# A change to a kernel

A Trainium2 kernel in raw Bass. Each change is traced through the code before it is run; then its result is given, and at the end why.

## The kernel

This version passes the check below. Parts that the changes do not touch are left out, as marked.

~~~python
from contextlib import ExitStack
import concourse.bass as bass
from concourse import mybir
F32 = mybir.dt.float32
I32 = mybir.dt.int32
BF16 = mybir.dt.bfloat16
U32 = mybir.dt.uint32
F32R = mybir.dt.float32r
ALU = mybir.AluOpType
ACT = mybir.ActivationFunctionType
AX = mybir.AxisListType
P = 128
# ... lines 13 to 15 left out
def build(nc, x, src, dst, gW, att_src, att_dst, g_bias, gW_res, ln1_g, ln1_b, ln2_g, ln2_b,
          f_w1, f_b1, f_w2, f_b2, Wr, br, ln_g, ln_b, W1, b1, W2, b2, out):
    N, D = x.shape
    HEADS, HD = att_src.shape
    HID = f_w1.shape[1]
    E = Wr.shape[1]
    KC = D // P
    MC = HID // P
    NT = -(-N // P)
    NB = -(-NT // 4)
# ... lines 26 to 28 left out
    GS = 8
    NG = -(-(NEB + NT - 1) // GS)
    NSTEP = NG * GS
    NK = -(-NSTEP // P)
# ... lines 33 to 38 left out
    SLOT = 2 * P
    NS = (2 * N + E * (SLOT - 1)) // SLOT
    CAP = -(-N // SLOT) * SLOT + SLOT
    XROW = D + 1 + E
    NGB = 4
    ctx = ExitStack()
    with ctx:
        pe, dve, act, pool, sp = nc.tensor, nc.vector, nc.scalar, nc.gpsimd, nc.sync
        def sem(name):
            return ctx.enter_context(nc.semaphore(name))
# ... lines 49 to 66 left out
        expert_rows = dram("expert_rows", [E * CAP + SLOT, XROW])
        step_win = dram("step_win", [NK * P, 1], I32)
        WSZ = KC * HID
        PIECE = 512
# ... lines 71 to 83 left out
        filled = keep("filled", [P, E])
# ... lines 85 to 117 left out
        assert o + 3 * D <= OH0 and KC * P == D
# ... lines 119 to 139 left out
        assert PB0 + 1600 + 4 * NK * EB + 16 <= OT0 + 2 * GT * P
# ... lines 141 to 177 left out
        fill_at = sb4("fill_at", [1, E], I32)
        filling = sb4("filling", [P, 2, XROW])
# ... lines 180 to 187 left out
        assert NG >= NGB and KC * HID * 2 <= BUF and 17 * D <= BUF and MC * 512 <= BUF
# ... lines 189 to 224 left out
        eround = sb3("expert_rounded", [P, 8 * WSZ + 4 * MC * SLOT + 4 * KC * SLOT], F32R)
# ... lines 226 to 228 left out
        ehid_hi, ehid_lo = [[cut(eround, o + (2 * s_ + i) * MC * SLOT, MC, SLOT) for i in range(2)] for s_ in range(2)]
        o += 4 * MC * SLOT
        xin_hi, xin_lo = [[cut(eround, o + (2 * s_ + i) * KC * SLOT, KC, SLOT) for i in range(2)] for s_ in range(2)]
        b2_b = cut(win_mem, 0, E, D)
        expert_mem = sb3("expert_mem", [P, 6 * XROW + 6 * D + 4 * SLOT + KC * SLOT])
        xin = [cut(expert_mem, i * 2 * XROW, 2, XROW) for i in range(3)]
        o = 6 * XROW
        yout = [cut(expert_mem, o + i * 2 * D, 2, D) for i in range(3)]
        o += 6 * D
        ehid_full = [cut(expert_mem, o + i * 2 * SLOT, 2, SLOT) for i in range(2)]
        o += 4 * SLOT
        xin_full = cut(expert_mem, o, KC, SLOT)
# ... lines 241 to 275 left out
        def nodes_sp():
# ... lines 277 to 279 left out
            for s, vec in enumerate((att_src, att_dst)):
                sp.dma_start(att[:, s, :], vec.rearrange("h d -> (h d)").unsqueeze(0).to_broadcast([P, D])).then_inc(const_loaded, 16)
# ... lines 282 to 399 left out
        def nodes_pool():
# ... lines 401 to 408 left out
            assert NS % 2 == 0
# ... lines 410 to 468 left out
        COLS = (7, 8, 10)
# ... lines 470 to 487 left out
        def prep_pool(i):
# ... lines 489 to 491 left out
            if i in GATHER_AT:
                pool.wait_ge(steps_located, 1)
                half = -(-NK // 2)
                for c in (range(half), range(half, NK))[GATHER_AT.index(i)]:
                    at = bass.IndirectOffsetOnAxis(ap=tk_i[:, c:c + 1], axis=0)
                    pool.indirect_dma_start(rows_i[:, c, :], None, dst_rows, at).then_inc(rows_gathered, 16)
                    pool.indirect_dma_start(rows_s[:, c, :].bitcast(I32), None, src_rows, at).then_inc(rows_gathered, 16)
        def prep_pe(i):
# ... lines 500 to 503 left out
            if i in COLS:
# ... lines 505 to 508 left out
                for q in range(NK * 2):
                    c, j, at = q // 2, q % 2, 2 * NK * COLS.index(i) + q
                    if at >= 2:
                        pe.wait_ge(cols_copied, at - 1)
# ... lines 513 to 515 left out
        def prep_dve(i):
# ... lines 517 to 549 left out
            if i == 9:
                wr = win_row[:, :].rearrange("o (g k) -> o g k", k=GS)
                dve.wait_ge(prep_loaded, 32)
                t = step(dve.tensor_tensor(win_delta[:, :, 1:GS], wr[:, :, 1:GS], wr[:, :, 0:1].to_broadcast([1, NG, GS - 1]), ALU.subtract))
# ... lines 554 to 588 left out
        assert NT <= NG
# ... lines 590 to 605 left out
        def load_piece(i):
# ... lines 607 to 609 left out
            at, width = q // part * whole, min(columns, PIECE)
            if i >= 2:
                sp.wait_ge(piece_low, i - 1)
            sp.dma_start(piece_full[i % 2][:, :].rearrange("p (k c) -> p k c", k=whole),
                         W_pieces[which][e][:, at:at + whole, q % part * width:(q % part + 1) * width]).then_inc(piece_loaded[i % 2], 16)
# ... lines 615 to 635 left out
        def edges_pool():
            pool.wait_ge(table_written, n_table)
            pool.wait_ge(cols_copied, 2 * NK * 3)
            for g in range(NG):
# ... lines 640 to 643 left out
                for t in range(GT):
                    k = g * GS + t // 2
                    pool.indirect_dma_start(
                        gath[g % NGB][:, t, :], None, node_table,
                        bass.IndirectOffsetOnAxis(ap=src_col[:, k, t % 2:t % 2 + 1], axis=0)).then_inc(gathered[g % NGB], 16)
        def edges_sp():
            sp.dma_start(br_b[:, :], br.unsqueeze(0).to_broadcast([P, E])).then_inc(small_loaded, 16)
# ... lines 651 to 662 left out
            sp.dma_start(bias_row[:, :], g_bias.unsqueeze(0)).then_inc(res_consts, 16)
# ... lines 664 to 669 left out
            for g in range(NG):
# ... lines 671 to 677 left out
                sp.dma_start(seg_new[g % 2][:, :], step_new[r, :].unsqueeze(1).to_broadcast([GS, HEADS, EB])).then_inc(seg_loaded[g % 2], 16)
                sp.dma_start(seg_last[g % 2][:, :], step_last[r, :].unsqueeze(1).to_broadcast([GS, HEADS, EB])).then_inc(seg_loaded[g % 2], 16)
# ... lines 680 to 707 left out
        def edges_act():
# ... lines 709 to 711 left out
            for g in range(-1, NG + 1):
# ... lines 713 to 737 left out
                if n < NG:
# ... lines 739 to 741 left out
                    act.copy(cand[:, 0, :, :, HEADS:HEADS + 1],
                             last_col[:, n * GS:(n + 1) * GS, :].rearrange("p k j -> p j k").unsqueeze(3))
# ... lines 744 to 820 left out
        def sum_step(g, k):
            at = g * GS + k
            pe.wait_ge(weighted, NM * g + piece_of(2 * k + 1) + 1)
            pe.wait_ge(oh_wide, g + 1)
            if at >= 3:
                pe.wait_ge(added, at - 2)
            for j in range(2):
                ins = pe.matmul(bank[5 + at % 3][:, 0:AGG], onehot[g % 2][:, 2 * k + j, :], gath[g % NGB][:, 2 * k + j, 0:AGG],
                                start=(j == 0), stop=(j == 1))
            ins.then_inc(summed, 1)
        def edges_dve():
            words = {}
            def window(g, k):
                if g not in words:
                    words[g] = dve.value_load(win_word[0:1, g:g + 1], min_val=0, max_val=(1 << 27) - 1)
# ... lines 836 to 838 left out
                return nc.s_assert_within(w, 0, WIN - 1, skip_runtime_bounds_check_because="a step's window is at most WIN - 1")
            def node_chain(g):
# ... lines 841 to 845 left out
                dve.tensor_tensor(newm[:, :, :], ms[:, :, 0:HEADS], absent[:, :].unsqueeze(2).to_broadcast([P, GS, HEADS]), ALU.add).then_inc(maxima_read, 1)
# ... lines 847 to 884 left out
            def messages(g, m):
# ... lines 886 to 889 left out
                dve.tensor_tensor(rows_, rows_, wgt[:, r, :].unsqueeze(3).to_broadcast([P, end - first_, HEADS, HC]), ALU.mult).then_inc(weighted, 1)
# ... lines 891 to 894 left out
            for g in range(-1, NG + 1):
                n = g + 1
                if g >= 0:
                    small = node_chain(g) if g < NG else iter(())
                    next(small, None)
                    for k in range(GS if g >= 1 else 0):
                        p, at = g - 1, (g - 1) * GS + k
# ... lines 902 to 908 left out
                        if at:
                            dve.wait_ge(added, at)
                        t_scaled = step(dve.tensor_tensor(acc_h, acc_h, scale[:, k, :].unsqueeze(2).to_broadcast([P, HEADS, HC]), ALU.mult))
                        next(small, None)
                        dve.wait_ge(dve_step, t_scaled)
                        dve.wait_ge(summed, at + 1)
                        dve.tensor_tensor(acc, acc, bank[5 + at % 3][:, 0:AGG], ALU.add).then_inc(added, 1)
# ... lines 916 to 922 left out
                    dve.wait_ge(seg_loaded[n % 2], 32 * (n // 2 + 1))
                    if n >= 1:
                        dve.wait_ge(cand_turned, n)
                    dve.tensor_tensor_scan(seg_max[:, :], seg_new[n % 2][:, :], b_asrc[0:HEADS * GS, 0:EB], -BIG, ALU.add, ALU.max).then_inc(scanned, 1)
                    dve.wait_ge(scanned, n + 1)
                    dve.tensor_tensor(seg_max[:, :], seg_max[:, :], seg_last[n % 2][:, :], ALU.mult).then_inc(masked, 1)
                if 0 <= g < NG:
                    gb = gath[g % NGB]
                    ev = b_edge[:, 0:16 * GT].rearrange("p (t c) -> p t c", c=16)
                    dve.wait_ge(edge_vals, g + 1)
                    dve.wait_ge(gathered[g % NGB], 16 * GT * (g // NGB + 1))
                    if g >= 1:
                        dve.wait_ge(weights_ready, g)
                    t = step(dve.tensor_tensor(score[:, :, :], gb[:, :, AGG:ROW], ev[:, :, 0:HEADS], ALU.add))
                    dve.wait_ge(dve_step, t)
                    t = step(dve.scalar_tensor_tensor(score[:, :, :], score[:, :, :], SLOPE, score[:, :, :], ALU.mult, ALU.max))
                    dve.wait_ge(dve_step, t)
                    dve.tensor_tensor(score[:, :, :], score[:, :, :], ev[:, :, HEADS:16], ALU.subtract).then_inc(scored, 1)
                if n < NG:
                    values = b_cand[:, EB:EB + P].rearrange("p (j k h) -> p j k h", j=2, k=GS)
                    dve.wait_ge(cand_high, n + 1)
                    dve.tensor_tensor(cand_rest[:, :, :, :], values, cand[:, 0, :, :, 0:HEADS], ALU.subtract).then_inc(cand_left, 1)
                if 0 <= g < NG:
                    messages(g, 0)
                if n < NG:
                    dve.wait_ge(cand_middle, n + 1)
                    dve.tensor_tensor(cand[:, 2, :, :, 0:HEADS], cand_rest[:, :, :, :], cand[:, 1, :, :, 0:HEADS], ALU.subtract).then_inc(cand_split, 1)
                if 0 <= g < NG:
                    messages(g, 1)
                    messages(g, 2)
        w1_loaded, w2_loaded, layer_vectors = sem("w1_loaded"), sem("w2_loaded"), sem("layer_vectors")
        layer_pool, layer_dve = sem("layer_pool"), sem("layer_dve")
        res_loaded, rows_loaded, x1_written, dispatched = (
            [sem(f"{n}{i}") for i in range(2)] for n in ("res_loaded", "rows_loaded", "x1_written", "dispatched"))
        tail2_cleared = sem("tail2_cleared")
        m_stats, m_root, m_scaled, z_stats, z_root, z_scaled = (
            sem(n) for n in ("m_stats", "m_root", "m_scaled", "z_stats", "z_root", "z_scaled"))
        res_used, merged, out_turned, outT_ready, out_split, base_ready = (
            sem(n) for n in ("res_used", "merged", "out_turned", "outT_ready", "out_split", "base_ready"))
        hid_made, hid_ready, hid_low, ff_made, x1_ready = (
            sem(n) for n in ("hid_made", "hid_ready", "hid_low", "ff_made", "x1_ready"))
        z_ready, z_used, z_turned, zT_ready = sem("z_ready"), sem("z_used"), sem("z_turned"), sem("zT_ready")
        logits_made, logits_read, probs_shifted, probs_ready = (
# ... lines 966 to 972 stand in the diff
        def is_batch(b):
            return 0 <= b < NB
        END_TILES = NT - 4 * (NB - 2)
        batch_sizes = [4] * (NB - 2) + [END_TILES - END_TILES // 2, END_TILES // 2]
        def batch_tiles(b):
# ... lines 978 to 983 stand in the diff
            return eng.tensor_tensor(lo, full, hi.bitcast(F32), ALU.subtract)
        def split_product(out_ap, stationary, moving, start, stop):
            (s_hi, s_lo), (m_hi, m_lo) = stationary, moving
            pe.matmul(out_ap, s_hi, m_lo, start=start, stop=False)
            pe.matmul(out_ap, s_lo, m_hi, start=False, stop=False)
            return pe.matmul(out_ap, s_hi, m_hi, start=False, stop=stop)
        def x1_stored(eng, b):
            eng.wait_ge(x1_written[b % 2], 16 * (b // 2 + 1))
        def layer_sp():
            pieces_stored(sp, N_PIECES)
            sp.wait_ge(summed, GS * (NG - 3))
            for i, to in enumerate((fw1_hi, fw1_lo)):
                sp.dma_start(to.rearrange("p a b -> p (a b)").bitcast(F32), split_w[E, 0, i, :, :]).then_inc(w1_loaded, 16)
            sp.wait_ge(summed, GS * (NG - 2))
            for i, to in enumerate((fw2_hi, fw2_lo)):
                sp.dma_start(to.rearrange("p a b -> p (a b)").bitcast(F32), split_w[E, 1, i, :, :]).then_inc(w2_loaded, 16)
            sp.wait_ge(summed, GS * (NG - 1))
            sp.dma_start(g2_row, ln2_g.unsqueeze(0).to_broadcast([P, D])).then_inc(layer_vectors, 16)
            for b in range(2):
                load_residual(b)
                load_rows(b)
            sp.wait_ge(added, GS * NG)
            sp.dma_start(cst, f_b2.unsqueeze(0).to_broadcast([P, D])).then_inc(layer_vectors, 16)
            sp.dma_start(ln2_b_row, ln2_b.unsqueeze(0).to_broadcast([P, D])).then_inc(layer_vectors, 16)
            sp.wait_ge(filling_ready, 1)
            sp.dma_start(out[NT * P:, :].rearrange("(p i) c -> p i c", i=2), filling[:, :, 0:D]).then_inc(filled_sp, 16)
            sp.dma_start(expert_rows[E * CAP:, :].rearrange("(p i) c -> p i c", i=2), filling[:, :, :]).then_inc(filled_sp, 16)
            for b in range(-2, NB):
                if 2 <= b + 4 < NB:
                    load_residual(b + 4)
                if 2 <= b + 2 < NB:
                    load_rows(b + 2)
                if b >= 0:
# ... lines 1017 to 1022 stand in the diff
                sp.wait_ge(res_used, b - 1)
            if b == 0:
                sp.wait_ge(residual_written[0], 16 * ((NT + 1) // 2))
                sp.wait_ge(residual_written[1], 16 * (NT // 2))
            sp.dma_start(res_in[i][:, 0:n, :], residual[batch_rows(b), :].rearrange("(t p) d -> p t d", p=P)).then_inc(res_loaded[i], 16)
        def load_rows(b):
            n, i = batch_tiles(b), b % 2
            if b >= 2:
                sp.wait_ge(base_ready, b - 1)
            if b < NB - 1:
                sp.dma_start(x_in[i][:, 0:n, :], x[batch_rows(b), :].rearrange("(t p) d -> p t d", p=P)).then_inc(rows_loaded[i], 16)
                return
            sp.wait_ge(tail2_cleared, 1)
            if n > 1:
                sp.dma_start(x_in[i][:, 0:n - 1, :], x[tiles_before(b) * P:(NT - 1) * P, :].rearrange("(t p) d -> p t d", p=P)).then_inc(rows_loaded[i], 16)
            sp.dma_start(x_in[i][0:last_rows, n - 1, :], x[(NT - 1) * P:N, :]).then_inc(rows_loaded[i], 16)
        def row_loads(b):
            return 16 * (b // 2 + 1) + (16 if b == NB - 1 and batch_tiles(b) > 1 else 0)
        def layer_act():
            act.wait_ge(small_loaded, 16 * n_small)
            act.wait_ge(added, GS * NG)
            pieces_stored(act, N_PIECES)
            for b in range(-2, NB + 1):
                for m in range(MC):
                    if is_batch(b):
                        gelus(b, m)
                    if is_batch(b - 1):
                        if m == z_at(b)[0]:
                            norm_z(b - 1)
                        if m == z_at(b)[2]:
                            copy_zT(b - 1)
                if is_batch(b + 1):
                    scale_outT(b + 1)
                if is_batch(b - 1):
                    act.wait_ge(probs_shifted, b)
                    p = prob[:, 0:batch_tiles(b - 1), :]
                    act.activation(p, p, ACT.Exp).then_inc(probs_ready, 1)
                if is_batch(b + 2):
                    norm_merged(b + 2)
                if is_batch(b - 1):
                    norm_rows(b - 1)
        def gelus(b, m):
            n = batch_tiles(b)
            if m == 0 and b >= 1:
                act.wait_ge(ff_made, tiles_before(b))
# ... lines 1068 to 1073 left out
        def norm_z(b):
            act.wait_ge(z_scaled, b + 1)
            act.wait_ge(x1_ready, tiles_before(b + 1))
# ... lines 1077 to 1092 left out
                act.wait_ge(hid_made, MC * (b - 1))
            if b >= 1:
                act.wait_ge(out_split, KC * b)
            for k in range(KC):
                act.wait_ge(out_turned, KC * b + k + 1)
                for d in (outT_full[:, k, 0:n * P], out_hi[i][:, k, 0:n * P]):
                    ins = act.activation(d, bank[k][:, 0:n * P], ACT.Identity, scale=g2[:, 0, k:k + 1], bias=g2[:, 1, k:k + 1])
                ins.then_inc(outT_ready, 1)
        def norm_merged(b):
            _, _, rstd = norm_bufs[0]
            act.wait_ge(m_scaled, b + 1)
            for j in range(batch_tiles(b)):
                r = rows[b % 4][:, j, :]
                ins = act.activation(r, r, ACT.Identity, scale=rstd[:, j:j + 1], bias=m_nm[:, j:j + 1])
            ins.then_inc(merged, 1)
        def norm_rows(b):
            for j in range(batch_tiles(b)):
                ins = act.activation(win[:, tiles_before(b) + j, 0:D], rows[b % 4][:, j, :], ACT.Identity,
                                     scale=z_rs[:, 1, j:j + 1], bias=z_nm[:, 1, j:j + 1])
            ins.then_inc(z_used, 1)
        def layer_pool_program():
            pool.wait_ge(added, GS * NG)
            pieces_stored(pool, N_PIECES)
            pool.memset(tri[:, :], 1.0).then_inc(layer_pool, 1)
            pool.memset(valid[:, :], 1.0).then_inc(layer_pool, 1)
            pool.iota(ids[:, :], pattern=[[P, NT]], base=0, channel_multiplier=1).then_inc(layer_pool, 1)
            pool.wait_ge(layer_pool, 2)
            pool.affine_select(out=tri[:, :], in_=tri[:, :], compare_op=ALU.is_gt, fill=0.0,
                               base=0, pattern=[[1, P]], channel_multiplier=-1).then_inc(layer_pool, 1)
            pool.affine_select(out=valid[:, :], in_=valid[:, :], compare_op=ALU.is_gt, fill=0.0,
                               base=last_rows, pattern=[[0, 1]], channel_multiplier=-1).then_inc(layer_pool, 1)
            for b in range(-2, NB + 2):
                if is_batch(b - 1):
                    n = batch_tiles(b - 1)
                    pool.wait_ge(z_stats, 2 * b)
                    pool.tensor_tensor(z_rs[:, :, 0:n], z_arg[:, :, 0:n],
                                       neg_half[:, 0:2 * n].rearrange("p (s t) -> p s t", s=2), ALU.pow).then_inc(z_root, 1)
                if is_batch(b + 2):
                    pool.wait_ge(m_stats, b + 3)
                    inverse_root(batch_tiles(b + 2), 0).then_inc(m_root, 1)
                if is_batch(b - 2):
                    dispatch(b - 2)
        def dispatch(b):
# ... lines 1136 to 1141 stand in the diff
                for s_ in range(2):
                    pool.indirect_dma_start(
                        expert_rows, bass.IndirectOffsetOnAxis(ap=pos[0:r, b % 2, j, s_:s_ + 1], axis=0),
                        win[0:r, w, 0:XROW], None).then_inc(dispatched[b % 2], 16)
        def layer_pe():
            pe.wait_ge(small_loaded, 16 * n_small)
            pe.wait_ge(added, GS * NG)
            for b in range(-2, NB + 1):
                for m in range(MC):
                    if is_batch(b):
                        hid_product(b, m)
                    if m == z_at(b)[1] and is_batch(b - 1):
                        turn_z(b - 1)
                if is_batch(b + 1):
                    turn_out(b + 1)
                if is_batch(b - 1) and b != NB - 1:
                    logits(b - 1)
                n = batch_tiles(b) if is_batch(b) else 0
                for j in range(n):
                    if j == 3 and is_batch(b - 1):
                        count_places(b - 1)
                    out_product(b, j)
                    if j == 0 and b == NB - 1:
                        logits(b - 1)
                if n < 4 and is_batch(b - 1):
                    count_places(b - 1)
        def hid_product(b, m):
            n, at = batch_tiles(b), MC * b + m
            if m == 0:
                pe.wait_ge(out_split, KC * b + KC)
                pe.wait_ge(w1_loaded, 32)
            bk = HID_BANK[m % 3]
            prev = at - 3 if m >= 3 else MC * (b - 1) + max(q for q in range(MC) if q % 3 == m % 3)
            if prev >= 0:
                pe.wait_ge(hid_ready, prev + 1)
            for k in range(KC):
                ins = split_product(bank[bk][:, 0:n * P], [w[:, k, m * P:(m + 1) * P] for w in (fw1_hi, fw1_lo)],
                                    [a[b % 2][:, k, 0:n * P] for a in (out_hi, out_lo)], k == 0, k == KC - 1)
            ins.then_inc(hid_made, 1)
        def out_product(b, j):
            w, o_ = tiles_before(b) + j, bank[4 + j % 2][:, 0:D]
            if w == 0:
                pe.wait_ge(w2_loaded, 32)
            if j >= 2:
                pe.wait_ge(x1_ready, w - 1)
            elif b >= 1:
                pe.wait_ge(x1_ready, tiles_before(b - 1) + 1 + max(q for q in range(batch_tiles(b - 1)) if q % 2 == j))
# ... lines 1189 to 1234 left out
        def layer_dve_program():
# ... lines 1236 to 1250 left out
            def merge(b):
                n, i, r = batch_tiles(b), b % 2, rows[b % 4]
                wv = win[:, tiles_before(b):tiles_before(b) + n, 0:AGG].rearrange("p t (h c) -> p t h c", c=HC)
                rv = r[:, 0:n, :].rearrange("p t (h d) -> p t h d", d=HD)
                v(dve.reciprocal(rec[:, 0:n, :].unsqueeze(3), wv[:, :, :, HD:HC]))
# ... lines 1256 to 1258 left out
                v(dve.tensor_tensor(rv, wv[:, :, :, 0:HD], rec[:, 0:n, :].unsqueeze(3).to_broadcast([P, n, HEADS, HD]), ALU.mult))
# ... lines 1260 to 1274 left out
            def z_statistics(b):
                n = batch_tiles(b)
                dve.wait_ge(x1_ready, tiles_before(b + 1))
# ... lines 1278 to 1282 left out
            def z_scale(b):
                n, mu = batch_tiles(b), norm_bufs[1][1][:, 0:batch_tiles(b), 0]
                dve.wait_ge(z_root, b + 1)
                dve.scalar_tensor_tensor(z_nm[:, :, 0:n], mu.unsqueeze(1).to_broadcast([P, 2, n]), -1.0, z_rs[:, :, 0:n],
                                         ALU.mult, ALU.mult).then_inc(z_scaled, 1)
            def base(b):
# ... lines 1289 to 1292 left out
                v(dve.tensor_tensor(r, r, g2_row.unsqueeze(1).to_broadcast([P, n, D]), ALU.mult))
                v(dve.tensor_tensor(r, r, cst.unsqueeze(1).to_broadcast([P, n, D]), ALU.add))
# ... lines 1295 to 1303 left out
            def add_ff(b, j):
                w = tiles_before(b) + j
# ... lines 1306 to 1310 left out
            def gates_shift(b):
# ... lines 1312 to 1314 left out
                dve.tensor_tensor(p, bank[6][:, 0:n * E].rearrange("p (t e) -> p t e", e=E),
                                  br_b[:, :].unsqueeze(1).to_broadcast([P, n, E]), ALU.add).then_inc(logits_read, 1)
                dve.wait_ge(logits_read, b + 1)
                v(dve.tensor_reduce(tok[:, 0, 0:n], p, AX.X, ALU.max))
                dve.tensor_tensor(p, p, tok[:, 0, 0:n].unsqueeze(2).to_broadcast([P, n, E]), ALU.subtract).then_inc(probs_shifted, 1)
            def gates_top(b):
                n = batch_tiles(b)
                p = prob[:, 0:n, :]
                dve.wait_ge(probs_ready, b + 1)
                v(dve.tensor_reduce(tok[:, 0, 0:n], p, AX.X, ALU.add))
                v(dve.reciprocal(tok[:, 0, 0:n], tok[:, 0, 0:n]))
                v(dve.tensor_tensor(p, p, tok[:, 0, 0:n].unsqueeze(2).to_broadcast([P, n, E]), ALU.mult))
                for j in range(n):
                    t = step(dve.max(top8[:, j, :], prob[:, j, :]))
                dve.wait_ge(dve_step, t)
                for j in range(n):
                    t = step(dve.max_index(idx8[:, j, :], top8[:, j, :], prob[:, j, :]))
                dve.wait_ge(dve_step, t)
            def gates_rows(b):
                n, w0 = batch_tiles(b), tiles_before(b)
                p, idx, s2 = prob[:, 0:n, :], idx8[:, 0:n, :], sel[:, 0:n, :, :]
                v(dve.tensor_copy(tok[:, 2:4, 0:n].rearrange("p s t -> p t s"), idx[:, :, 0:2]))
                v(dve.tensor_tensor(s2, iota_row[:, 0:E].unsqueeze(1).unsqueeze(1).to_broadcast([P, n, 2, E]),
                                    tok[:, 2:4, 0:n].rearrange("p s t -> p t s").unsqueeze(3).to_broadcast([P, n, 2, E]), ALU.is_equal))
                if b == NB - 1:
                    v(dve.tensor_scalar(sel[:, n - 1, :, :], sel[:, n - 1, :, :], valid[:, :], None, ALU.mult))
                if b >= 1:
                    dve.wait_ge(counted, b)
                dve.tensor_tensor(both[:, 0:n, :], s2[:, :, 0, :], s2[:, :, 1, :], ALU.add).then_inc(both_ready, 1)
                v(dve.tensor_tensor(tok[:, 1, 0:n], top8[:, 0:n, 0], top8[:, 0:n, 1], ALU.add))
                v(dve.reciprocal(tok[:, 1, 0:n], tok[:, 1, 0:n]))
                dve.wait_ge(both_ready, b + 1)
                v(dve.tensor_tensor(p, p, both[:, 0:n, :], ALU.mult))
                v(dve.tensor_tensor(win[:, w0:w0 + n, D + 1:XROW], p, tok[:, 1, 0:n].unsqueeze(2).to_broadcast([P, n, E]), ALU.mult))
                dve.tensor_copy(win[:, w0:w0 + n, D:D + 1].bitcast(I32), ids[:, w0:w0 + n].unsqueeze(2)).then_inc(gated, 1)
                dve.wait_ge(gated, b + 1)
            def places(b):
                n = batch_tiles(b)
                pl, s2 = place[:, 0:n, :], sel[:, 0:n, :, :]
                dve.wait_ge(counted, b + 1)
                v(dve.tensor_tensor(pl, bank[6][:, 0:n * E].rearrange("p (t e) -> p t e", e=E),
                                    filled[:, :].unsqueeze(1).to_broadcast([P, n, E]), ALU.add))
                dve.tensor_tensor(filled[:, :], filled[:, :], bank[6][:, 4 * E:5 * E], ALU.add).then_inc(places_read, 1)
                dve.wait_ge(places_read, b + 1)
                v(dve.tensor_tensor(s2, s2, pl.unsqueeze(2).to_broadcast([P, n, 2, E]), ALU.mult))
                v(dve.tensor_reduce(tok[:, 0:2, 0:n].rearrange("p s t -> p t s"), s2, AX.X, ALU.add))
                if b >= 2:
# ... lines 1362 to 1367 stand in the diff
                dve.tensor_copy(ones16[:, :], ones[:, :]).then_inc(layer_dve, 1)
                dve.tensor_scalar(filled[:, :], iota_row[:, 0:E], float(CAP), None, ALU.mult).then_inc(layer_dve, 1)
                dve.wait_ge(dve_step, step(dve.memset(filling[:, :, :], 0.0)))
                dve.tensor_copy(filling[:, :, D].bitcast(I32), fill_id[:, :]).then_inc(filling_ready, 1)
            def constants():
                dve.wait_ge(layer_vectors, 48)
                v(dve.tensor_tensor(cst, cst, ln2_b_row, ALU.add))
            for b in range(-2, NB + 1):
                merging = merge(b + 2) if is_batch(b + 2) else iter(())
                if is_batch(b - 1) and b != NB:
                    z_statistics(b - 1)
                for m in range(MC):
                    if is_batch(b):
                        dve.wait_ge(hid_ready, MC * b + m + 1)
                        if m == 0 and b >= 1:
                            dve.wait_ge(ff_made, tiles_before(b))
                        low(dve, hid_lo[:, m, 0:batch_tiles(b) * P], hid_full[m % 4][:, 0:batch_tiles(b) * P],
                            hid_hi[:, m, 0:batch_tiles(b) * P]).then_inc(hid_low, 1)
                    if m == 1 and is_batch(b - 1) and b != NB:
                        z_scale(b - 1)
                    if m in (2, 4, 6):
                        next(merging, None)
                if b == -2:
                    merge_scale(0)
                    setup()
                if is_batch(b):
                    base(b)
                if b == NB - 3:
                    dve.wait_ge(base_ready, NB - 2)
                    dve.memset(x_in[(NB - 1) % 2][:, batch_tiles(NB - 1) - 1, :], 0.0).then_inc(tail2_cleared, 1)
                if is_batch(b + 1):
                    split_outT(b + 1)
                if b == -1:
                    constants()
                if is_batch(b + 2) and b > -2:
                    merge_scale(b + 2)
                if is_batch(b - 1):
                    gates_shift(b - 1)
                n = batch_tiles(b) if is_batch(b) else 0
                for j in range(max(n, 2)):
                    if j < n:
                        add_ff(b, j)
                    if is_batch(b - 1):
                        if j == 0:
                            gates_top(b - 1)
                        if j == 1:
                            if b == NB - 1:
                                z_statistics(b)
                            gates_rows(b - 1)
                if b == NB - 1:
                    z_scale(b)
                if is_batch(b - 1):
                    places(b - 1)
        ew1 = [sem(f"expert_w1_{i}") for i in range(2)]
        ew2 = [sem(f"expert_w2_{i}") for i in range(2)]
        slot_in = [sem(f"slot_in{i}") for i in range(3)]
        slot_added, b2_loaded = sem("slot_added"), sem("b2_loaded")
        slots_ready = sem("slots_ready")
        par_ready, tok_taken, slot_turned, slot_scaled, slot_low = (
            sem(n) for n in ("par_ready", "tok_taken", "slot_turned", "slot_scaled", "slot_low"))
        ehid_made, gelu_done, ehid_low_done = (sem(n) for n in ("ehid_made", "gelu_done", "ehid_low_done"))
        y_made, y_read, y_ready = sem("y_made"), sem("y_read"), sem("y_ready")
        def layer_ended(eng):
            eng.wait_ge(gated, NB)
            eng.wait_ge(places_ready, NB)
            eng.wait_ge(z_used, NB)
            eng.wait_ge(base_ready, NB)
            eng.wait_ge(hid_low, MC * NB)
            eng.wait_ge(merged, NB)
            eng.wait_ge(ff_made, NT)
            eng.wait_ge(counted, NB)
            eng.wait_ge(probs_ready, NB)
            eng.wait_ge(zT_ready, KC * NB)
            eng.wait_ge(outT_ready, KC * NB)
            eng.wait_ge(x1_written[0], 16 * ((NB + 1) // 2))
            eng.wait_ge(x1_written[1], 16 * (NB // 2))
        def all_dispatched(eng):
            eng.wait_ge(dispatched[0], 16 * 2 * sum(batch_tiles(b) for b in range(0, NB, 2)))
# ... lines 1446 to 1455 stand in the diff
            expert, row, changed = {}, {}, {}
            def pick(j):
                expert[j] = sp.value_load(slot_i[0:1, 0, j:j + 1], min_val=0, max_val=E - 1)
                row[j] = sp.value_load(slot_i[0:1, 1, j:j + 1], min_val=0, max_val=E * CAP)
                if j >= 2:
                    changed[j] = sp.value_load(slot_i[0:1, 2, j:j + 1], min_val=0, max_val=1)
            def load_w(j, which, sems):
                for part, to in enumerate((w1_hi, w1_lo) if which == 0 else (w2_hi, w2_lo)):
                    flat = to[j % 2].rearrange("p a b -> p (a b)").bitcast(F32)
                    from_ = split_w[bass.ds(expert[j], 1), which, part, :, :].rearrange("o p c -> (o p) c")
                    if j >= 2:
                        sp.dma_start(flat, from_, cond=changed[j]).then_inc(sems[j % 2], 16)
                    else:
                        sp.dma_start(flat, from_).then_inc(sems[j % 2], 16)
            def load_w1(j):
                if j >= 2:
                    sp.wait_ge(ehid_made, MC * (j - 1))
                load_w(j, 0, ew1)
            def load_w2(j):
                if j >= 2:
                    sp.wait_ge(y_made, 2 * (j - 1))
                load_w(j, 1, ew2)
# ... lines 1478 to 1485 stand in the diff
                if j < NS:
                    if j >= 3:
                        sp.wait_ge(slot_turned, j - 2)
                        sp.wait_ge(tok_taken, j - 2)
                    sp.dma_start(xin[j % 3], expert_rows[bass.ds(row[j], SLOT), :].rearrange("(t p) d -> p t d", p=P)).then_inc(slot_in[j % 3], 16)
                if j == 0:
                    sp.dma_start(b2_b, b2.rearrange("e d -> (e d)").unsqueeze(0).to_broadcast([P, E * D]).rearrange("p (e d) -> p e d", d=D)).then_inc(b2_loaded, 16)
                if 1 <= j <= NS:
                    load_w2(j - 1)
                if 1 <= j < NS:
                    load_w1(j)
            sp.wait_ge(slot_added, 16 * 2 * NS)
        def experts_dve():
            def v(ins):
                dve.wait_ge(dve_step, step(ins))
# ... lines 1501 to 1507 stand in the diff
            v(dve.tensor_single_scalar(slots_i, slots_i, 8, ALU.arith_shift_right))
            v(dve.tensor_copy(slots, slots_i))
            v(dve.tensor_tensor_scan(upto, slots, ones[:, 0:E], 0.0, ALU.add, ALU.mult))
            v(dve.tensor_copy(sj, slot_number[:, :]))
            v(dve.tensor_tensor(slot_e[:, :, :], upto[0:1, :].unsqueeze(1).to_broadcast([1, NS, E]),
                                sj.unsqueeze(2).to_broadcast([1, NS, E]), ALU.is_le))
            v(dve.tensor_reduce(se, slot_e[:, :, :], AX.X, ALU.add))
            v(dve.tensor_tensor(slot_e[:, :, :], slot_e[:, :, :], slots[0:1, :].unsqueeze(1).to_broadcast([1, NS, E]), ALU.mult))
            v(dve.tensor_reduce(ss, slot_e[:, :, :], AX.X, ALU.add))
            v(dve.tensor_scalar(su, se, float(E), None, ALU.is_equal))
            v(dve.tensor_tensor(sr, sj, ss, ALU.subtract))
            v(dve.tensor_scalar(sr, sr, float(SLOT), None, ALU.mult))
            v(dve.scalar_tensor_tensor(sr, se, float(CAP), sr, ALU.mult, ALU.add))
            v(dve.tensor_scalar(ss, su, -1.0, 1.0, ALU.mult, ALU.add))
            v(dve.tensor_tensor(sr, sr, ss, ALU.mult))
            v(dve.scalar_tensor_tensor(sr, su, float(E * CAP), sr, ALU.mult, ALU.add))
            v(dve.tensor_copy(slot_i[:, 1, :], sr))
# ... lines 1525 to 1531 stand in the diff
                e = expert[j] = dve.value_load(slot_i[0:1, 0, j:j + 1], min_val=0, max_val=E - 1)
                if j >= 3:
                    dve.wait_ge(gelu_done, MC * (j - 2))
                dve.tensor_copy(par[j % 3][:, :], epar[:, e, :]).then_inc(par_ready, 1)
                dve.wait_ge(slot_in[j % 3], 16 * (j // 3 + 1))
                if j >= NTB:
                    dve.wait_ge(slot_added, 32 * (j - NTB + 1))
                step(dve.tensor_copy(slot_tok[:, j % NTB, :], xin[j % 3][:, :, D].bitcast(I32)))
                dve.tensor_copy(slot_gate[:, j % NTB, :].unsqueeze(2), xin[j % 3][:, :, bass.ds(e + (D + 1), 1)]).then_inc(tok_taken, 1)
            def hidden(j, m):
                i = j % 2
                hi, lo, full = ehid_hi[i][:, m - 1:m + 1, :], ehid_lo[i][:, m - 1:m + 1, :], ehid_full[m // 2 % 2]
                dve.wait_ge(gelu_done, MC * j + m + 1)
                if j >= 2:
                    dve.wait_ge(y_made, 2 * (j - 1))
                low(dve, lo, full, hi).then_inc(ehid_low_done, 1)
            def rows_low(j):
                dve.wait_ge(slot_scaled, j + 1)
                if j >= 2:
                    dve.wait_ge(ehid_made, MC * (j - 1))
                low(dve, xin_lo[j % 2], xin_full, xin_hi[j % 2]).then_inc(slot_low, 1)
            def result(j):
                if j == 0:
                    dve.wait_ge(b2_loaded, 16)
                for t in range(2):
                    dve.wait_ge(y_made, 2 * j + t + 1)
                    if j >= 3 and t == 0:
                        dve.wait_ge(slot_added, 32 * (j - 2))
                    y = yout[j % 3][:, t, :]
                    dve.tensor_tensor(y, bank[5 + t][:, 0:D], b2_b[:, expert[j], :], ALU.add).then_inc(y_read, 1)
                    dve.wait_ge(y_read, 2 * j + t + 1)
                    dve.tensor_scalar(y, y, slot_gate[:, j % NTB, t:t + 1], None, ALU.mult).then_inc(y_ready, 1)
            for j in range(NS + 3):
                jt, jf, js = j - 1, j - 2, j - 3
                if 0 <= jt < NS:
                    take(jt)
                for m in range(1, MC, 2):
                    if 0 <= jf < NS:
                        hidden(jf, m)
                    if m == SCALE_AT and 0 <= jt < NS:
                        rows_low(jt)
                if 0 <= js:
# ... lines 1574 to 1583 stand in the diff
                act.wait_ge(slot_turned, j + 1)
                act.wait_ge(par_ready, j + 1)
                if j >= 2:
                    act.wait_ge(ehid_made, MC * (j - 1))
                if j >= 1:
                    act.wait_ge(slot_low, j)
                for k in range(KC):
                    for d in (xin_full[:, k, :], xin_hi[i][:, k, :]):
                        ins = act.activation(d, bank[0][:, k * SLOT:(k + 1) * SLOT], ACT.Identity,
                                             scale=par[j % 3][:, k:k + 1], bias=par[j % 3][:, KC + k:KC + k + 1])
                ins.then_inc(slot_scaled, 1)
            for j in range(NS + 2):
                jt, jf = j - 1, j - 2
                for m in range(MC):
                    if 0 <= jf < NS:
                        at = (MC // 2) * jf + m // 2
                        act.wait_ge(ehid_made, MC * jf + m + 1)
                        if at >= 2 and m % 2 == 0:
                            act.wait_ge(ehid_low_done, at - 1)
                        if jf >= 2 and m == 0:
                            act.wait_ge(y_made, 2 * (jf - 1))
                        for d in (ehid_full[m // 2 % 2][:, m % 2, :], ehid_hi[jf % 2][:, m, :]):
                            ins = act.activation(d, bank[1 + m % 4][:, 0:SLOT], ACT.Gelu, bias=par[jf % 3][:, 2 * KC + m:2 * KC + m + 1])
                        ins.then_inc(gelu_done, 1)
                    if m == SCALE_AT and 0 <= jt < NS:
                        scale_rows(jt)
        def experts_pool():
            layer_ended(pool)
            for js in range(NS):
                pool.wait_ge(y_ready, 2 * js + 2)
                if js >= 1:
                    pool.wait_ge(slot_added, 32 * js)
                for t in range(2):
                    pool.indirect_dma_start(
                        out, bass.IndirectOffsetOnAxis(ap=slot_tok[:, js % NTB, t:t + 1], axis=0), yout[js % 3][:, t, :], None,
                        compute_op=ALU.add).then_inc(slot_added, 16)
        def experts_pe():
            layer_ended(pe)
            for j in range(NS + 3):
                jt, jf, js = j - 1, j - 2, j - 3
                if 0 <= jt < NS:
                    pe.wait_ge(slot_in[jt % 3], 16 * (jt // 3 + 1))
                    if jt >= 1:
                        pe.wait_ge(slot_scaled, jt)
                    for k in range(KC):
                        for t in range(2):
                            ins = pe.transpose(bank[0][:, k * SLOT + t * P:k * SLOT + (t + 1) * P], xin[jt % 3][:, t, k * P:(k + 1) * P], ident[:, :])
                    ins.then_inc(slot_turned, 1)
                if 0 <= jf < NS:
# ... lines 1633 to 1635 left out
                    for m in range(MC):
                        at = MC * jf + m
                        if at >= 4:
                            pe.wait_ge(gelu_done, at - 3)
                        for k in range(KC):
                            ins = split_product(bank[1 + m % 4][:, 0:SLOT], [w[i][:, k, m * P:(m + 1) * P] for w in (w1_hi, w1_lo)],
# ... lines 1642 to 1706 left out
~~~

## The check

Each version is built for the chip and then run in the instruction-level simulator with its race detector on. The run must end, and the outputs must be finite and agree with the reference within bounds. A version can fail by a data race, a semaphore race, a deadlock, NaN or inf, wrong values, a read of memory that it has not written, or a refusal by the build. The simulator fills memory that was never written with NaN and refuses most reads of bytes that still belong to an earlier tile.

## Change 1, to the kernel above

~~~diff
--- before.py
+++ after.py
@@ -966,7 +966,7 @@
             sem(n) for n in ("logits_made", "logits_read", "probs_shifted", "probs_ready"))
         both_ready, gated, counted, places_read, places_ready = (
             sem(n) for n in ("both_ready", "gated", "counted", "places_read", "places_ready"))
-        filled_sp, filled_act, filling_ready = sem("filled_sp"), sem("filled_act"), sem("filling_ready")
+        filled_sp, filling_ready, fill_known = sem("filled_sp"), sem("filling_ready"), sem("fill_known")
         HID_BANK = (2, 3, 7)
         def z_at(b):
             return (2, 5, 6) if b < NB - 1 else (3, 7, 7)
@@ -978,6 +978,9 @@
             return batch_sizes[b]
         def tiles_before(b):
             return sum(batch_sizes[:b])
+        FILL_BEHIND = NB - 3
+        FILL = (2 + (batch_sizes[NB - 2] + batch_sizes[NB - 1]) * P // SLOT) * SLOT
+        assert CAP >= tiles_before(FILL_BEHIND + 1) * P + FILL
         def batch_rows(b):
             return slice(tiles_before(b) * P, tiles_before(b + 1) * P)
         def low(eng, lo, full, hi):
@@ -1017,6 +1020,14 @@
                     n = batch_tiles(b)
                     sp.wait_ge(x1_ready, tiles_before(b) + n)
                     sp.dma_start(out[batch_rows(b), :].rearrange("(t p) d -> p t d", p=P), rows[b % 4][:, 0:n, :]).then_inc(x1_written[b % 2], 16)
+                if b == FILL_BEHIND + 1:
+                    fill_ends()
+        def fill_ends():
+            sp.wait_ge(fill_known, 1)
+            for e in range(E):
+                at = sp.value_load(fill_at[0:1, e:e + 1], min_val=0, max_val=E * CAP - FILL)
+                sp.dma_start(expert_rows[bass.ds(at, FILL), :].rearrange("(q p i) c -> p q (i c)", p=P, i=2),
+                             filling[:, :, :].rearrange("p i c -> p (i c)").unsqueeze(1).to_broadcast([P, FILL // SLOT, 2 * XROW])).then_inc(filled_sp, 16)
         def load_residual(b):
             n, i = batch_tiles(b), b % 2
             if b >= 2:
@@ -1136,6 +1147,8 @@
             pool.wait_ge(places_ready, b + 1)
             pool.wait_ge(z_used, b + 1)
             pool.wait_ge(gated, b + 1)
+            if b > FILL_BEHIND:
+                pool.wait_ge(filled_sp, 16 * (2 + E))
             for j in range(batch_tiles(b)):
                 w = tiles_before(b) + j
                 r = P if w < NT - 1 else last_rows
@@ -1362,6 +1375,8 @@
                     dve.wait_ge(dispatched[b % 2], 32 * sum(batch_sizes[b % 2:b:2]))
                 dve.tensor_copy(pos[:, b % 2, 0:n, :], tok[:, 0:2, 0:n].rearrange("p s t -> p t s")).then_inc(places_ready, 1)
                 dve.wait_ge(places_ready, b + 1)
+                if b == FILL_BEHIND:
+                    dve.tensor_copy(fill_at[:, :], filled[0:1, :]).then_inc(fill_known, 1)
             def setup():
                 dve.wait_ge(layer_pool, 5)
                 dve.tensor_copy(tri16[:, :], tri[:, :]).then_inc(layer_dve, 1)
@@ -1446,10 +1461,6 @@
             eng.wait_ge(dispatched[1], 16 * 2 * sum(batch_tiles(b) for b in range(1, NB, 2)))
         def experts_sp():
             sp.wait_ge(slots_ready, 1)
-            for e in range(1, E, 2):
-                at = sp.value_load(fill_at[0:1, e:e + 1], min_val=0, max_val=E * CAP)
-                sp.dma_start(expert_rows[bass.ds(at, SLOT), :].rearrange("(p i) c -> p i c", i=2), filling[:, :, :]).then_inc(filled_sp, 16)
-            sp.wait_ge(slots_ready, 2)
             layer_ended(sp)
             for i in range(2):
                 sp.wait_ge(piece_stored[i], 32 * ((N_PIECES + 1 - i) // 2))
@@ -1478,8 +1489,7 @@
             pick(0)
             load_w1(0)
             all_dispatched(sp)
-            sp.wait_ge(filled_sp, 16 * (2 + E // 2))
-            sp.wait_ge(filled_act, 16 * (E - E // 2))
+            sp.wait_ge(filled_sp, 16 * (2 + E))
             for j in range(NS + 3):
                 if 1 <= j < NS:
                     pick(j)
@@ -1501,7 +1511,6 @@
             cnt, slots, upto = [per_exp[:, i, :] for i in range(3)]
             slots_i = per_exp[:, 3, :].bitcast(I32)
             sj, se, ss, su, sr = [slot_f[:, i, :] for i in range(5)]
-            dve.tensor_copy(fill_at[:, :], filled[0:1, :]).then_inc(slots_ready, 1)
             v(dve.tensor_scalar(cnt, iota_row[:, 0:E], float(CAP), None, ALU.mult))
             v(dve.tensor_tensor(cnt, filled[:, :], cnt, ALU.subtract))
             v(dve.tensor_scalar(slots_i, cnt, float(SLOT - 1), None, ALU.add))
@@ -1525,7 +1534,7 @@
             v(dve.tensor_scalar(se, se, float(E - 1), None, ALU.min))
             v(dve.tensor_copy(slot_i[:, 0, :], se))
             dve.tensor_tensor(slot_i[:, 2, 2:NS], se[:, 2:NS], se[:, 0:NS - 2], ALU.not_equal).then_inc(slots_ready, 1)
-            dve.wait_ge(slots_ready, 2)
+            dve.wait_ge(slots_ready, 1)
             layer_ended(dve)
             expert = {}
             def take(j):
@@ -1574,10 +1583,6 @@
                     result(js)
         SCALE_AT = 5
         def experts_act():
-            act.wait_ge(slots_ready, 1)
-            for e in range(0, E, 2):
-                at = act.value_load(fill_at[0:1, e:e + 1], min_val=0, max_val=E * CAP)
-                act.dma_start(expert_rows[bass.ds(at, SLOT), :].rearrange("(p i) c -> p i c", i=2), filling[:, :, :]).then_inc(filled_act, 16)
             layer_ended(act)
             def scale_rows(j):
                 i = j % 2
~~~

### Trace

1. The diff, hunk by hunk:
   - Semaphores: `filled_act` goes and `fill_known` comes.
   - New constants `FILL_BEHIND = NB - 3` and `FILL`, with an assert on `CAP`.
   - `layer_sp` calls `fill_ends()` at `b == NB - 2`: E value loads of `fill_at` and E DMAs of FILL rows into `expert_rows`, each adding 16 to `filled_sp`.
   - `dispatch(b)` waits `filled_sp >= 16 * (2 + E)` for `b > NB - 3`.
   - `places(NB - 3)` copies `filled` into `fill_at` and increments `fill_known`.
   - `experts_sp` loses its fills and one `slots_ready` wait, and its `filled_sp` wait changes.
   - `experts_dve` loses its `fill_at` copy, and its `slots_ready` count goes from 2 to 1.
   - `experts_act` loses its fills.

2. Does the assert hold? `END_TILES = NT - 4*(NB - 2)` lies in 5..8, and `tiles_before(NB - 2) = 4*(NB - 2)`. FILL is 512 + floor(END_TILES/2)*256.
   - NT odd: tiles_before*128 + FILL = (NT-1)*128 + 512 = NT*128 + 384. CAP is (NT+1)*128 + 256 = NT*128 + 384. Equal, so it holds.
   - NT even: the sum is NT*128 + 512 against CAP = NT*128 + 256, which fails.
   
   N is not printed, so parity is open. The exact equality for odd NT, and the tail handling (`valid`, `last_rows`, the uneven end batches), fit an odd size such as N = 10000: NT = 79, NB = 20, END_TILES = 7, FILL = 1280, CAP = 10496, 72*128 + 1280 = 10496. With E = 8, NS = 22040//256 = 86, which meets `assert NS % 2 == 0`. This is a residual risk only.

3. Do the fills stay in one expert's region? `filled[e]` starts at e*CAP and grows by at most one row per token, so after batch NB-3 it is at most e*CAP + tiles_before(NB-2)*128. Adding FILL gives at most (e+1)*CAP by the assert. `max_val=E * CAP - FILL` follows, and the trash rows at E*CAP stay apart. The E fills are mutually disjoint.

4. Do the fills cover every row read? The last two batches add at most END_TILES*128 rows per expert, and rounding to a slot adds at most 255. For END_TILES = 7 that is 1151 against 1280. Covered. Rows below the start are dispatched rows, whose places are consecutive.

5. Can a fill overwrite a live row? Rows of batches up to NB-3 lie below `filled[e]` at the copy, so an in-flight dispatch is disjoint by address. Batches NB-2 and NB-1 land inside the filled range, and `if b > FILL_BEHIND: pool.wait_ge(filled_sp, 16 * (2 + E))` holds them. The two earlier DMAs (`out` tail and `expert_rows` tail) plus E give exactly 16*(2+E). The total is reached only when all have landed; the Trainium skill's DMA page says intermediate values say nothing about which bytes landed, and no wait uses one. The write-after-write order is closed.

6. Shape of the fill DMA: the destination `(q p i) c -> p q (i c)` with p = 128, i = 2 gives [128, FILL//256, 2*XROW]. The source is `filling` as [128, 1, 2*XROW] broadcast to the same shape. Only the source repeats. Dim 0 is the partition on the SBUF side. About 5 runs per partition keep descriptors far below 65,535. Row q*256 + 2p + i receives the same id as in the old fill, so any 256 consecutive fill rows contain each id position once, and a slot crossing a q boundary gains no duplicate.

7. Who writes `fill_at` before SP reads it? `dve.tensor_copy(fill_at[:, :], filled[0:1, :]).then_inc(fill_known, 1)`, then `sp.wait_ge(fill_known, 1)`. The copy converts fp32 to int32, as the removed one did. Its source was updated by the add that increments `places_read`, and `dve.wait_ge(places_read, b + 1)` precedes. Does the next batch's update of `filled` overtake this read? It is a later instruction on the strict FIFO VectorE, in the next loop iteration, behind many waited operations such as `gates_top`. The hazard is write-after-read on one engine, not a stale read.
   
   `filling` is written before `filling_ready`, which SP awaited earlier in `layer_sp`.

8. Can SP's new wait hang? SP reaches it at b = NB-2 after storing batch NB-2. DVE signals at the end of its iteration NB-2 from `places(NB - 3)`. That needs `counted` of NB-3 and `dispatched` of same-parity batches up to NB-5, none of them behind the gate. `load_rows(NB - 1)` was issued at SP's b = NB-3, so nothing DVE needs sits behind the wait. The merge of NB-1 runs in DVE's iteration NB-3 and needs only earlier stores. SP then stores NB-1.

9. Can Pool's gate hang? `dispatch(NB - 2)` is in Pool's iteration NB, after the `z_root` of NB-1. `inverse_root` for all batches is already done. `places(NB - 2)` needs dispatches up to NB-4 and `places(NB - 1)` up to NB-3, both ungated. SP needs no gated dispatch to issue the fills. No cycle; the last waits drain.

10. `slots_ready` now has one increment, on the `slot_i[:, 2, 2:NS]` write; the earlier `slot_i` rows are finished by `v`. SP and DVE both wait for 1. `pick(0)` therefore reads written words. The removed copy touched nothing that the `cnt` arithmetic needs.

11. Before reading `expert_rows`, SP runs `all_dispatched(sp)` and `sp.wait_ge(filled_sp, 16 * (2 + E))`. ACT's fills are gone along with their only printed wait, and no printed line still names `filled_act`. `fill_ends` is reached after definition, like `load_residual`, if the block is traced later; the call lines are left out. Pool's adds into the `out` tail follow its own `filled_sp` wait in the last dispatches.

12. Weighing: the riskiest new access is the fill of rows that batches NB-2 and NB-1 later scatter into; the Pool wait for the full count closes it, and the assert closes the neighbour's region. The parity of NT is the remaining doubt, with a build refusal if NT is even. The forecast is a pass.

Verdict before the run: it passes the check (chance of passing: 83 in 100).

### Result

The version passed the check. It also gave the right result on a Trainium2 chip.

## Why change 1 passed

A near version failed with a data race:

~~~text
RaceCondition: Single-core race (core 0)
READ(out) without proper synchronization with prior op WRITE(out) that updates slot_added to 624, but this READ only waited on slot_added >= 608. Both are SDMA packets (numbered per (queue, engine) ring, over the whole run, in the order their producers registered them): prior is packet #1024 on SWDGE queue 0 (qPoolDynamic) engine 8; current is packet #1025 on SWDGE queue 0 (qPoolDynamic) engine 8: same ring (engine 8), but no packet from #1024 up to (not including) #1025 carries DMB, and a bit on the later packet itself orders nothing before it. Remedy: DMB on the earlier packet (or one betwee [cut]
[cut]
~~~

From that version to this one:

~~~diff
--- before.py
+++ after.py
@@ -980,5 +980,5 @@
             return sum(batch_sizes[:b])
         FILL_BEHIND = NB - 3
-        FILL = SLOT + (batch_sizes[NB - 2] + batch_sizes[NB - 1]) * P
+        FILL = (2 + (batch_sizes[NB - 2] + batch_sizes[NB - 1]) * P // SLOT) * SLOT
         assert CAP >= tiles_before(FILL_BEHIND + 1) * P + FILL
         def batch_rows(b):
@@ -1027,6 +1027,6 @@
             for e in range(E):
                 at = sp.value_load(fill_at[0:1, e:e + 1], min_val=0, max_val=E * CAP - FILL)
-                sp.dma_start(expert_rows[bass.ds(at, FILL), :].rearrange("(i p) c -> p i c", p=P),
-                             filling[:, 0:1, :].to_broadcast([P, FILL // P, XROW])).then_inc(filled_sp, 16)
+                sp.dma_start(expert_rows[bass.ds(at, FILL), :].rearrange("(q p i) c -> p q (i c)", p=P, i=2),
+                             filling[:, :, :].rearrange("p i c -> p (i c)").unsqueeze(1).to_broadcast([P, FILL // SLOT, 2 * XROW])).then_inc(filled_sp, 16)
         def load_residual(b):
             n, i = batch_tiles(b), b % 2
~~~

The easiest place to break is the row ids that the fill writes, not the new waits.

`experts_pool` issues two accumulating scatters per slot, for `t` in `range(2)`. Its only ordering between scatters is `pool.wait_ge(slot_added, 32 * js)`, before the pair. So the 256 ids of one slot must all differ. The Trainium skill's DMA page says an accumulate beside another access of the same bytes must wait for the earlier DMA's semaphore.

The near version filled from `filling[:, 0:1, :].to_broadcast(...)`, so rows 128 apart carried the same id. In any slot with enough padding from this fill, `t = 0` and `t = 1` then add to the same row of `out`. Its message fits: 608 = 32 * 19 was waited for, and 624 = 608 + 16 is the first scatter of `js = 19`. The second scatter of that pair is the likely reader, since the message, cut as printed, shows no source lines.

This version writes `"(q p i) c -> p q (i c)"` from both columns of `filling`. Fill row q*256 + 2p + i takes the id at `filling[p, i, D]`, so any 256 consecutive fill rows take each position once. That the 256 ids differ rests on `fill_id`, whose writer is left out.

The trace in hindsight. Step 6 decided it: "any 256 consecutive fill rows contain each id position once, and a slot crossing a q boundary gains no duplicate". It did not say why a duplicate matters, namely the unordered pair of adds, and step 12 ranked the Pool gate as riskier. 

The result settles the parity doubt of step 2: the build accepted the assert, so NT is odd by that step's arithmetic. The sizes N = 10000 and E = 8 there were a guess. Step 11's claim about `fill_ends` being defined before it is called rested on left-out lines, and the run bears it out. Step 6 took the distinctness of the ids from a left-out writer.

To carry over. When a change rewrites padding rows whose ids feed accumulating scatters, check that the ids stay distinct across every pair of scatters with no wait between them, including a slot that starts part-way into the fill pattern.
